# A change to a kernel

A Trainium2 kernel in Tile for eight cores. Each change is traced through the code before it is run; then its result is given, and at the end why.

## The inputs

From the reference program:

~~~python
kernel_name = 'mk_adaln_d1_jaxref_r4_555c22'
~~~

The reference program's inputs, by name, type and shape, before any split over the cores:

~~~text
L0_attn_x: bfloat16 [4, 512, 512]
L0_attn_Wq: bfloat16 [512, 2048]
L0_attn_bq: bfloat16 [2048]
L0_attn_Wk: bfloat16 [512, 2048]
L0_attn_bk: bfloat16 [2048]
L0_attn_Wv: bfloat16 [512, 2048]
L0_attn_bv: bfloat16 [2048]
L0_attn_Wo: bfloat16 [2048, 512]
L0_attn_bo: bfloat16 [512]
L0_ffn_gate_weight: bfloat16 [8, 512]
L0_ffn_w_gate: bfloat16 [8, 352, 512]
L0_ffn_w_up: bfloat16 [8, 352, 512]
L0_ffn_w_down: bfloat16 [8, 512, 352]
L0_ffn_sw_gate: bfloat16 [704, 512]
L0_ffn_sw_up: bfloat16 [704, 512]
L0_ffn_sw_down: bfloat16 [512, 704]
L0_c: bfloat16 [4, 512]
L0_wmod: bfloat16 [512, 3072]
~~~

## The kernel

This version passes the check below.

~~~python
from contextlib import ExitStack
import concourse.bass as bass
from concourse import mybir
from concourse.libnrt import PhysicalAddress, get_dma_mask_from_physical, logical_to_physical_core_id
BF = mybir.dt.bfloat16
F32 = mybir.dt.float32
I32 = mybir.dt.int32
ACT = mybir.ActivationFunctionType
ALU = mybir.AluOpType
AX = mybir.AxisListType
PSUM = bass.MemoryType.PSUM
ALL = [list(range(8))]
MESH = ("core_a", "core_b", "hbm")
P = 128
def phys_of(arm, rank):
    lg = arm.logical - arm.logical % 8 + rank
    return logical_to_physical_core_id(lg, arm.node_id_4, trn_type="TRN2")
def route(arm, rank):
    phys = phys_of(arm, rank)
    pa = PhysicalAddress.from_phys(phys, node_id=arm.node_id_4)
    return dict(pid=pa.pnc, routing_id=pa.rid, dma_engine_mask=get_dma_mask_from_physical(arm.pa.phys, phys))
def engines(arm, src, dst):
    return bin(get_dma_mask_from_physical(phys_of(arm, src), phys_of(arm, dst))).count("1")
def input_shard_spec():
    return {
        "L0_attn_x": (("core_a", "core_b"), None, None),
        "L0_c": (("core_a", "core_b"), None),
        "L0_attn_Wq": (None, "hbm"),
        "L0_attn_bq": ("hbm",),
        "L0_attn_Wk": (None, "hbm"),
        "L0_attn_bk": ("hbm",),
        "L0_attn_Wv": (None, "hbm"),
        "L0_attn_bv": ("hbm",),
        "L0_ffn_w_gate": (MESH, None, None),
        "L0_ffn_w_up": (MESH, None, None),
        "L0_ffn_w_down": (MESH, None, None),
        "L0_ffn_sw_gate": (MESH, None),
        "L0_ffn_sw_up": (MESH, None),
        "L0_ffn_sw_down": (None, MESH),
    }
def kernel(tc, ins, outs):
    nc = tc.nc
    out = outs[0]
    x_d = ins["L0_attn_x"]
    wq_d, wk_d, wv_d, wo_d = (ins["L0_attn_" + k] for k in ("Wq", "Wk", "Wv", "Wo"))
    bq_d, bk_d, bv_d, bo_d = (ins["L0_attn_" + k] for k in ("bq", "bk", "bv", "bo"))
    gw_d = ins["L0_ffn_gate_weight"]
    wmod_d, c_d = ins["L0_wmod"], ins["L0_c"]
    pid_s = nc.sync.partition_id()
    pid_v = nc.vector.partition_id()
    pid_g = nc.gpsimd.partition_id()
    SC = 1.0 / (128.0 ** 0.5)
    with ExitStack() as top:
        top.enter_context(tc.manual_schedule())
        pool = lambda name, bufs=1, **k: top.enter_context(tc.tile_pool(name=name, bufs=bufs, **k))
        per = pool("per")
        dram = pool("drm", space=bass.MemoryType.DRAM)
        w8 = pool("w8")
        xpool = pool("x2p")
        bab = pool("bab")
        px_ = pool("pexp", bufs=3)
        sp = pool("small", bufs=8)
        dp = pool("diag", bufs=2)
        pA = pool("pA", bufs=3, space=PSUM)
        pT = pool("pT", bufs=2, space=PSUM)
        pO = pool("pO", bufs=2, space=PSUM)
        pY = pool("pY", bufs=1, space=PSUM)
        gu = [[per.tile([P, 8, 2, 440], BF, name="gu%d%d" % (a, z)) for z in range(2)] for a in range(2)]
        wd = per.tile([P, 8, 3, 512], BF, name="wd")
        wdr = dram.tile([8, 56, 512], BF, name="wdr")
        grow = dram.tile([1, 512], F32, name="grow")
        cwr = dram.tile([1, 1024], BF, name="cwr")
        recd = dram.tile([4, 512, 512], BF, name="recd")
        wdc = per.tile([112, 4, 512], BF, name="wdc")
        ident = per.tile([P, P], BF, name="ident")
        maskb = per.tile([P, 512], BF, name="maskb")
        gab = per.tile([P, 512], F32, name="gab")
        gbb = per.tile([P, 512], F32, name="gbb")
        modc = per.tile([P, 16], F32, name="modc")
        col, sg = (per.tile([P, 4], F32, name=nm) for nm in ("col", "sg"))
        hl = per.tile([P, 2, 4], BF, name="hl")
        gwT = per.tile([P, 4, 8], BF, name="gwT")
        sc2 = per.tile([P, 4, 2], BF, name="sc2")
        mh = per.tile([P, 1], F32, name="mh")
        kT = per.tile([P, 8, 512], BF, name="kT")
        vv = per.tile([P, 4, 1024], BF, name="vv")
        kTp = per.tile([P, 8, 512], BF, name="kTp")
        vvp = per.tile([P, 4, 1024], BF, name="vvp")
        qT = per.tile([P, 16, 32, 8], BF, name="qT")
        oT = per.tile([P, 16, 256], BF, name="oT")
        xp = per.tile([P, 2, 512], BF, name="xp")
        one1 = per.tile([1, P], BF, name="one1")
        cxs = ExitStack()
        late = []
        def flush():
            while late:
                late.pop(0)()
        class Unit:
            def __init__(self, pr, u):
                self.pr, self.u = pr, u
                self.kk, self.vv = (kT, vv) if pr < 4 else (kTp, vvp)
                self.ib = 1 if u else 0
                self.heads = (2 * pr, 2 * pr + 1) if u == 0 else (2 * pr + u - 1,)
                self.nz = len(self.heads)
                self.w = 512 if u else 256
            def logits(self):
                w = self.w
                self.s = s = pA.tile([P, 512], F32, name="s", tag="a")
                for z, h in enumerate(self.heads):
                    nc.tensor.matmul(s[:, z * w:(z + 1) * w], lhsT=qT[:, h, self.ib * 16:(self.ib + 1) * 16, :].rearrange("p a b -> p (a b)"),
                                     rhs=self.kk[:, h % 8, 0:w], start=True, stop=True)
            def rowmax(self):
                self.nm = sp.tile([P, 2], F32, name="nm", tag="nm")
                w = self.w
                for z in range(self.nz):
                    x = self.s[:, z * w:(z + 1) * w]
                    nc.vector.tensor_tensor_reduce(out=x, in0=x, in1=maskb[:, 512 - w:512], scale=-1.0, scalar=3e38, op0=ALU.add, op1=ALU.min,
                                                   accum_out=self.nm[:, z:z + 1])
            def exps(self):
                self.sm = sp.tile([P, 2], F32, name="sm", tag="sm")
                self.p = px_.tile([P, 512], BF, name="p", tag="p")
                w = self.w
                for z in range(self.nz):
                    nc.scalar.activation(self.p[:, z * w:(z + 1) * w], self.s[:, z * w:(z + 1) * w], ACT.Exp, scale=-1.0, bias=self.nm[:, z:z + 1], accum_out=self.sm[:, z:z + 1])
            def recip(self):
                self.rs = sp.tile([P, 2], F32, name="rs", tag="rs")
                nc.vector.reciprocal(self.rs[:, 0:self.nz], self.sm[:, 0:self.nz])
            def diag(self):
                self.dg = dp.tile([P, 2, P], BF, name="dg", tag="dg")
                for z in range(self.nz):
                    nc.vector.tensor_scalar(out=self.dg[:, z, :], in0=ident[:], scalar1=self.rs[:, z:z + 1], scalar2=None, op0=ALU.mult)
            def turn(self):
                self.t = pT.tile([P, 512], F32, name="t", tag="t")
                self.blocks, at = [], 0
                for q in range(4):
                    f = 64 if (q + 1) * P % self.w == 0 else 0
                    nc.tensor.matmul(self.t[:, at:at + P - f], lhsT=self.p[:, q * P:(q + 1) * P], rhs=self.dg[:, q * P // self.w, f:P], start=True, stop=True)
                    self.blocks.append((f, at, at + P - f))
                    at += P - f
            def turned(self, copy):
                self.ts = px_.tile([P, 448], BF, name="ts", tag="ts")
                n = self.blocks[-1][2]
                copy(self.ts[:, 0:n], self.t[:, 0:n])
            def values(self):
                nsb = self.w // P
                if self.u < 2:
                    Unit.o = pO.tile([P, 2, P], F32, name="o", tag="o")
                for z, h in enumerate(self.heads):
                    for sb in range(nsb):
                        f, a0, a1 = self.blocks[z * nsb + sb]
                        nc.tensor.matmul(Unit.o[:, h % 2, f:P], lhsT=self.vv[:, sb, (h % 8) * P:(h % 8 + 1) * P], rhs=self.ts[:, a0:a1],
                                         start=(sb == 0), stop=(sb == nsb - 1))
            def valued(self):
                if self.u != 1:
                    nc.scalar.copy(oT[:, 2 * self.pr:2 * self.pr + 2, self.ib * P:(self.ib + 1) * P], Unit.o[:])
        with ExitStack() as ph1:
            ppool = lambda name, bufs=1, **k: ph1.enter_context(tc.tile_pool(name=name, bufs=bufs, **k))
            b4 = ppool("b4")
            e = ppool("early")
            cT = e.tile([P, 4], BF, name="cT")
            with nc.allow_non_contiguous_dma(reason="small"):
                nc.scalar.dma_start(out=cT[:], in_=c_d[0].rearrange("(n p) -> p n", p=P))
                bkc = e.tile([P, 8], BF, name="bkc")
                bqc = e.tile([P, 8], BF, name="bqc")
            xs = bab.tile([P, 4, 512], BF, name="xs", tag="bA")
            xv = x_d[0].rearrange("(n p) d -> p n d", p=P)
            for z in ((0, 1), (1, 2), (2, 4)):
                nc.sync.dma_start(out=xs[:, z[0]:z[1], :], in_=xv[:, z[0]:z[1], :])
            wmv = wmod_d.rearrange("(n p) f -> p n f", p=P)
            def load_wm(g, tag):
                w = (bab if tag == "bB" else b4).tile([P, 4, 512], BF, name="wm%d" % g, tag=tag)
                nc.sync.dma_start(out=w[:], in_=wmv[:, :, g * 512:(g + 1) * 512])
                return w
            wm0 = load_wm(0, "bB")
            wm1 = load_wm(1, "bC")
            wk = w8.tile([P, 4, 1024], BF, name="wk", tag="wA")
            wv = w8.tile([P, 4, 1024], BF, name="wv", tag="wB")
            wq = w8.tile([P, 4, 1024], BF, name="wq", tag="wC")
            wkv = wk_d.rearrange("(n p) f -> p n f", p=P)
            nc.sync.dma_start(out=wk[:, :, 0:256], in_=wkv[:, :, 0:256])
            nc.sync.dma_start(out=wk[:, :, 256:1024], in_=wkv[:, :, 256:1024])
            with nc.allow_non_contiguous_dma(reason="small"):
                nc.sync.dma_start(out=bkc[:], in_=bk_d.rearrange("(n p) -> p n", p=P))
            nc.sync.dma_start(out=wq[:], in_=wq_d.rearrange("(n p) f -> p n f", p=P))
            nc.sync.dma_start(out=wv[:], in_=wv_d.rearrange("(n p) f -> p n f", p=P))
            nc.gpsimd.memset(ident[:], 0.0)
            nc.gpsimd.affine_select(out=ident[:], in_=ident[:], compare_op=ALU.not_equal, fill=1.0, base=0,
                                    pattern=[[-1, P]], channel_multiplier=1)
            nc.gpsimd.memset(mh[:], -0.5)
            nc.gpsimd.memset(maskb[:, 0:256], 0.0)
            nc.gpsimd.memset(one1[:], 1.0)
            it = e.tile([P, 1], I32, name="it")
            it2 = e.tile([P, 1], I32, name="it2")
            nc.gpsimd.iota(it[:], pattern=[[0, 1]], base=0, channel_multiplier=1)
            si = e.tile([P, 256], BF, name="si")
            nc.gpsimd.iota(si[:], pattern=[[1, 256]], base=0, channel_multiplier=0, allow_small_or_imprecise_dtypes=True)
            zero = qT[:, 0:2].rearrange("p a b c -> p (a b c)")
            nc.vector.memset(zero, 0.0)
            heat = pY.tile([P, 512], F32, name="heat", tag="y")
            def warm(n):
                for _ in range(n):
                    nc.tensor.matmul(heat[:], lhsT=zero[:, 0:P], rhs=zero, start=True, stop=True)
            warm(10)
            cf = e.tile([P, 4], F32, name="cf")
            ce = e.tile([P, 4], F32, name="ce")
            stats = e.tile([P, 4, 6], F32, name="stats")
            mv = e.tile([P, 4, 2], F32, name="mv")
            rstd = e.tile([P, 4], F32, name="rstd")
            xn = b4.tile([P, 4, 512], BF, name="xn", tag="bD")
            hT = e.tile([P, 4, 512], BF, name="hT")
            def mod_parts(w, pool, tag):
                ps = pool.tile([P, 4, 2], F32, name="pmc", tag=tag)
                for m in range(4):
                    for k in range(4):
                        nc.tensor.matmul(ps[:, m, :], lhsT=w[:, k, m * P:(m + 1) * P], rhs=sc2[:, k, :], start=(k == 0), stop=(k == 3))
                return ps
            def mod_cols(w, slot, plus1):
                ps = mod_parts(w, pO, "o")
                dst = modc[:, slot * 4:slot * 4 + 4]
                def evac():
                    nc.vector.tensor_reduce(out=dst, in_=ps[:], axis=AX.X, op=ALU.add)
                    if plus1:
                        nc.vector.tensor_scalar(out=dst, in0=dst, scalar1=plus1, scalar2=None, op0=ALU.add)
                return evac
            def mod_rows(w, dst, half, pool, tag, row=None):
                ps = mod_parts(w, pool, tag)
                def signs():
                    nc.vector.tensor_reduce(out=col[:], in_=ps[:], axis=AX.X, op=ALU.add)
                    nc.vector.tensor_scalar(out=sg[:], in0=col[:], scalar1=0.0, scalar2=0.5, op0=ALU.is_ge, op1=ALU.subtract)
                    nc.vector.scalar_tensor_tensor(out=col[:], in0=col[:], scalar=2.0, in1=sg[:], op0=ALU.mult, op1=ALU.mult)
                late.append(signs)
                yield
                flush()
                nc.gpsimd.tensor_scalar(out=col[:], in0=col[:], scalar1=0.25, scalar2=2.0 * half, op0=ALU.max, op1=ALU.mult)
                nc.gpsimd.tensor_tensor(out=col[:], in0=col[:], in1=sg[:], op=ALU.mult)
                if row is not None:
                    with nc.allow_non_contiguous_dma(reason="small"):
                        nc.sync.dma_start(out=row[0].rearrange("(m p) -> p m", p=P), in_=col[:])
                    nc.sync.dma_start(out=dst[:], in_=row[:].to_broadcast([P, 512]))
                    return
                nc.gpsimd.tensor_copy(hl[:, 0, :], col[:])
                nc.gpsimd.tensor_tensor(out=hl[:, 1, :], in0=col[:], in1=hl[:, 0, :], op=ALU.subtract)
                yield
                yield
                yield
                bc = pool.tile([P, 512], F32, name="bc", tag=tag)
                for m in range(4):
                    for q in range(2):
                        nc.tensor.matmul(bc[:, m * P:(m + 1) * P], lhsT=hl[:, q, m:m + 1].to_broadcast([P, P]), rhs=ident[:], start=(q == 0), stop=(q == 1))
                late.append(lambda: nc.scalar.copy(dst[:], bc[:]))
                yield
            if True:
                nc.scalar.activation(ce[:], cT[:], ACT.Tanh, scale=0.5)
                nc.gpsimd.tensor_scalar(out=ce[:], in0=ce[:], scalar1=0.5, scalar2=0.5, op0=ALU.mult, op1=ALU.add)
                nc.gpsimd.tensor_tensor(out=cf[:], in0=ce[:], in1=cT[:], op=ALU.mult)
                nc.gpsimd.tensor_copy(sc2[:, :, 0], cf[:])
                nc.gpsimd.tensor_tensor(out=sc2[:, :, 1], in0=cf[:], in1=sc2[:, :, 0], op=ALU.subtract)
                for z in range(2):
                    for n in (2 * z, 2 * z + 1):
                        nc.vector.bn_stats(out=stats[:, n, :], in_=xs[:, n, :])
                    for n in (2 * z, 2 * z + 1):
                        nc.vector.bn_aggr(out=mv[:, n, :], in_=stats[:, n, :])
                    zz = slice(2 * z, 2 * z + 2)
                    nc.vector.tensor_scalar(out=rstd[:, zz], in0=mv[:, zz, 1], scalar1=1e-5, scalar2=None, op0=ALU.add)
                    nc.gpsimd.tensor_tensor(out=rstd[:, zz], in0=rstd[:, zz], in1=mh[:].to_broadcast([P, 2]), op=ALU.pow)
                warm(6)
                ev = [mod_cols(wm0, 0, 0.0)]
                warm(2)
                ev.append(mod_cols(wm1, 1, 1.0))
                for n in range(4):
                    nc.vector.tensor_scalar(out=xn[:, n, :], in0=xs[:, n, :], scalar1=mv[:, n, 0:1], scalar2=rstd[:, n:n + 1],
                                            op0=ALU.subtract, op1=ALU.mult)
                    if n > 1:
                        ev[n - 2]()
                for hc in range(4):
                    tp = (pT if hc < 2 else pA).tile([P, 512], BF, name="tp", tag="t" if hc < 2 else "a")
                    for n in range(4):
                        nc.tensor.transpose(tp[:, n * P:(n + 1) * P], xn[:, n, hc * P:(hc + 1) * P], ident[:])
                    if hc % 2 == 0:
                        nc.vector.tensor_scalar(out=hT[:, hc, :], in0=tp[:], scalar1=modc[:, 4 + hc:5 + hc], scalar2=modc[:, hc:hc + 1],
                                                op0=ALU.mult, op1=ALU.add)
                    else:
                        nc.scalar.activation(hT[:, hc, :], tp[:], ACT.Identity, bias=modc[:, hc:hc + 1], scale=modc[:, 4 + hc:5 + hc])
                nc.vector.tensor_scalar(out=it2[:], in0=it[:], scalar1=3, scalar2=3, op0=ALU.arith_shift_right, op1=ALU.logical_shift_left)
                tf = e.tile([P, 2], F32, name="tf")
                nc.vector.tensor_tensor(out=it2[:], in0=it2[:], in1=it[:], op=ALU.add)
                nc.vector.tensor_copy(tf[:, 0:1], it2[:])
                nc.vector.tensor_scalar(out=tf[:, 1:2], in0=tf[:, 0:1], scalar1=8.0, scalar2=None, op0=ALU.add)
                tj = e.tile([P, 1], F32, name="tj")
                nc.vector.tensor_copy(tj[:], tf[:, bass.ds(pid_v % 2, 1)])
                nc.vector.tensor_scalar(out=maskb[:, 256:512], in0=si[:], scalar1=tj[:], scalar2=-1e30, op0=ALU.is_gt, op1=ALU.mult)
                with nc.allow_non_contiguous_dma(reason="small"):
                    nc.gpsimd.dma_start(out=bqc[:], in_=bq_d.rearrange("(n p) -> p n", p=P))
                bvb = e.tile([P, 1024], BF, name="bvb")
                nc.gpsimd.dma_start(out=bvb[:], in_=bv_d.rearrange("(o f) -> o f", o=1).to_broadcast([P, 1024]))
                bkf = e.tile([P, 8], F32, name="bkf")
                bqf = e.tile([P, 8], F32, name="bqf")
                bqs = e.tile([P, 8], F32, name="bqs")
                nc.vector.tensor_copy(bkf[:], bkc[:])
                nc.vector.tensor_copy(bqf[:], bqc[:])
                nc.vector.tensor_scalar(out=bqs[:], in0=bqc[:], scalar1=SC, scalar2=None, op0=ALU.mult)
            hTr = e.tile([P, 2, 4, 256], BF, name="hTr")
            jg = pid_g % 2
            nc.gpsimd.tensor_copy(hTr[:, 0], hT[:, :, bass.ds(jg * 256, 256)])
            nc.gpsimd.tensor_copy(hTr[:, 1], hT[:, :, bass.ds(256 - jg * 256, 256)])
            raws = []
            for a in range(2):
                wr, ws = ins["L0_ffn_" + ("w_gate", "w_up")[a]], ins["L0_ffn_" + ("sw_gate", "sw_up")[a]]
                raw = bab.tile([P, 4, 512], BF, name="raw%d" % a, tag="b" + "AB"[a])
                raws.append(raw)
                nc.sync.dma_start(out=raw[:, 0:2, :], in_=wr[0, 0:256].rearrange("(n p) h -> p n h", p=P))
                nc.sync.dma_start(out=raw[0:96, 2, :], in_=wr[0, 256:352])
                nc.sync.dma_start(out=raw[96:128, 2, :], in_=ws[0:32])
                nc.sync.dma_start(out=raw[0:56, 3, :], in_=ws[32:88])
            rawd = b4.tile([P, 4, 512], BF, name="rawd", tag="bC")
            nc.sync.dma_start(out=rawd[:, :, 0:352], in_=ins["L0_ffn_w_down"][0].rearrange("(n p) f -> p n f", p=P))
            nc.sync.dma_start(out=rawd[:, :, 352:440], in_=ins["L0_ffn_sw_down"].rearrange("(n p) f -> p n f", p=P))
            gwr = e.tile([8, 512], BF, name="gwr")
            nc.gpsimd.dma_start(out=gwr[:], in_=gw_d[:, :])
            xr = x_d[0].rearrange("(i r z) d -> i r z d", i=2, r=16)
            for ib in range(2):
                nc.sync.dma_start(out=xp[:, ib, :], in_=xr[ib][:, bass.ds((pid_s % 2) * 8, 8), :])
            cx = cxs.enter_context(tc.collective(
                replica_groups=ALL, sems=9,
                shared_outs=[kTp[:], vvp[:], wd[:], wdr[:]] + [gu[a][z][:] for a in range(2) for z in range(2)]))
            def swap(i, dst, src):
                for arm in tc.SwitchCoreId([mybir.EngineType.Pool]):
                    to = route(arm, (arm.logical % 8) ^ 1)
                    cx.remote_dma(dst[:].rearrange("p a b -> p (a b)"), src[:].rearrange("p a b -> p (a b)"), remote_sem=cx.sems[i], **to)
            for h in range(8):
                ps = pA.tile([P, 512], F32, name="pk", tag="a")
                for k in (0, 1, 2, 3):
                    nc.tensor.matmul(ps[:], lhsT=wk[:, k, h * P:(h + 1) * P], rhs=hT[:, k, :], start=(k == 0), stop=(k == 3))
                nc.scalar.activation(kT[:, h, :], ps[:], ACT.Identity, bias=bkf[:, h:h + 1])
            wov = wo_d.rearrange("(z n p) f -> z p n f", p=P, z=2)
            wo0 = w8.tile([P, 8, 512], BF, name="wo0", tag="wA")
            nc.sync.dma_start(out=wo0[:], in_=wov[bass.ds(pid_s % 2, 1)].squeeze(0))
            swap(0, kTp, kT)
            waits = []
            def gather_gu(hz, mg, si_):
                for a in range(2):
                    pool, tag = ((pT, "t"), (pT, "t"), (pY, "y"), (pO, "o"))[2 * hz + a]
                    tp = pool.tile([P, 2, 512], BF, name="tp2", tag=tag)
                    for z in range(2):
                        for n in range(4):
                            w = 128 if n < 3 else 56
                            nc.tensor.transpose(tp[:, z, n * P:n * P + w], raws[a][0:w, n, (2 * hz + z) * P:(2 * hz + z + 1) * P], ident[0:w, 0:w])
                    def send(a=a, tp=tp):
                        if a:
                            nc.vector.tensor_copy(mg[:, 2 * a:2 * a + 2], tp[:, :, 0:440])
                        else:
                            nc.scalar.copy(mg[:, 2 * a:2 * a + 2], tp[:, :, 0:440])
                        inc = cx.remote_dma_broadcast_einops(gu[a][hz][:].rearrange("p r k f -> p r (k f)"), mg[:, 2 * a:2 * a + 2].rearrange("p k f -> p (k f)"),
                                                             remote_sem=cx.sems[si_ + a], repeat="R p f -> S p R f")
                        waits.append((cx.sems[si_ + a], inc, gu[a][hz][:]))
                    late.append(send)
                    yield
            def values(n, cc, pool, tag):
                ps = pool.tile([P, 512], F32, name="pv", tag=tag)
                for k in range(4):
                    nc.tensor.matmul(ps[:], lhsT=hT[:, k, n * P:(n + 1) * P], rhs=wv[:, k, cc * 512:(cc + 1) * 512], start=(k == 0), stop=(k == 3))
                late.append(lambda: nc.vector.tensor_tensor(out=vv[:, n, cc * 512:(cc + 1) * 512], in0=ps[:], in1=bvb[:, cc * 512:(cc + 1) * 512], op=ALU.add))
            def queries(half):
                for c2 in range(4):
                    ps = (pA, pY, pO)[half + half * (c2 % 2)].tile([P, 2, 8, 32], F32, name="pq", tag="ayo"[half + half * (c2 % 2)])
                    for z in range(2):
                        cb = 2 * c2 + z
                        for k in range(4):
                            nc.tensor.matmul(ps[:, z].rearrange("p a b -> p (a b)"), lhsT=wq[:, k, cb * P:(cb + 1) * P], rhs=hTr[:, half, k, :],
                                             start=(k == 0), stop=(k == 3))
                    def evac(c2=c2, ps=ps):
                        dst = qT[:, half * 8:half * 8 + 8]
                        for z in range(2):
                            cb = 2 * c2 + z
                            if c2 % 2:
                                nc.vector.tensor_scalar(out=dst[:, :, :, cb], in0=ps[:, z], scalar1=bqf[:, cb:cb + 1], scalar2=SC, op0=ALU.add, op1=ALU.mult)
                            else:
                                nc.scalar.activation(dst[:, :, :, cb], ps[:, z], ACT.Identity, bias=bqs[:, cb:cb + 1], scale=SC)
                    late.append(evac)
                    yield
            for _ in queries(0):
                flush()
            mgu0 = b4.tile([P, 4, 440], BF, name="mgu0", tag="bD")
            for _ in gather_gu(0, mgu0, 2):
                flush()
            values(0, 0, pO, "o")
            wo = [wo0[:, h, :] for h in range(8)]
            def landed(i, dst):
                for arm in tc.SwitchCoreId([mybir.EngineType.Pool]):
                    cx.wait_inc(cx.sems[i], bin(route(arm, (arm.logical % 8) ^ 1)["dma_engine_mask"]).count("1"), acquire=[dst[:]])
            def rest():
                for n, cc in ((1, 0), (0, 1), (1, 1)):
                    values(n, cc, pO, "o")
                    yield
                landed(0, kTp)
                for i, (n, cc) in enumerate(((2, 0), (3, 0), (2, 1), (3, 1))):
                    values(n, cc, *((pO, "o") if i % 2 else (pY, "y")))
                    yield
                swap(1, vvp, vv)
                wm2 = load_wm(2, "bD")
                mdw = w8.tile([P, 8, 512], BF, name="mdw", tag="wB")
                md = mdw[:, 0:4]
                nc.sync.dma_start(out=mdw[:, 4:8, :], in_=wmv[:, :, 4 * 512:5 * 512])
                wm4 = mdw[:, 4:8]
                for _ in queries(1):
                    yield
                rest.w35 = w35 = w8.tile([P, 8, 512], BF, name="w35", tag="wC")
                nc.sync.dma_start(out=w35[:, 0:4, :], in_=wmv[:, :, 3 * 512:4 * 512])
                wm3 = w35[:, 0:4]
                landed(1, vvp)
                mgu1 = xpool.tile([P, 4, 440], BF, name="mgu1", tag="x2")
                yield from gather_gu(1, mgu1, 4)
                nc.sync.dma_start(out=kT[:, 6, :], in_=bo_d.rearrange("(o f) -> o f", o=1).to_broadcast([P, 512]))
                wov1 = wov[bass.ds((pid_s + 1) % 2, 1)].squeeze(0)
                for z in range(2):
                    w = bab.tile([P, 4, 512], BF, name="wo1%d" % z, tag="b" + "AB"[z])
                    nc.sync.dma_start(out=w[:], in_=wov1[:, 4 * z:4 * z + 4, :])
                    wo.extend(w[:, h, :] for h in range(4))
                for n in range(4):
                    w = 128 if n < 3 else 56
                    tp = (pO if n % 2 else pY).tile([P, 512], BF, name="tp3", tag="yo"[n % 2])
                    for z in range(4):
                        nc.tensor.transpose(tp[0:w, z * P:(z + 1) * P], rawd[:, z, n * P:n * P + w], ident[:])
                    late.append(lambda n=n, w=w, tp=tp: nc.vector.tensor_copy(md[0:w, n, :], tp[0:w, :]))
                    if n % 2:
                        yield
                inc = cx.remote_dma_broadcast_einops(wd[:].rearrange("p r a f -> p r (a f)"), md[:, 0:3, :].rearrange("p a f -> p (a f)"), remote_sem=cx.sems[6], repeat="R p f -> S p R f")
                waits.append((cx.sems[6], inc, wd[:]))
                inc = cx.remote_dma_broadcast_einops(wdr[:], md[0:56, 3, :], remote_sem=cx.sems[7], repeat="R p f -> S R p f")
                waits.append((cx.sems[7], inc, wdr[:]))
                tp = pT.tile([P, 4, 8], BF, name="tpg", tag="t")
                for k in range(4):
                    nc.tensor.transpose(tp[:, k, :], gwr[:, k * P:(k + 1) * P], ident[0:8, 0:8])
                late.append(lambda: nc.vector.tensor_copy(gwT[:], tp[:]))
                yield from mod_rows(wm2, gab, 1.0, pO, "o")
                late.append(mod_cols(wm4, 3, 1.0))
                yield
                late.append(mod_cols(wm3, 2, 0.0))
                yield
            units = [Unit(pr, 0) for pr in range(4)] + [Unit(pr, u) for pr in range(4) for u in (1, 2)]
            units += [Unit(pr, 0) for pr in range(4, 8)] + [Unit(pr, u) for pr in range(4, 8) for u in (1, 2)]
            NU = len(units)
            def step(k):
                at = lambda i: units[i] if 0 <= i < NU else None
                if at(k + 4):
                    at(k + 4).logits()
                if at(k + 1):
                    at(k + 1).recip()
                if at(k + 2):
                    at(k + 2).exps()
                if at(k + 3):
                    at(k + 3).rowmax()
                if at(k + 1):
                    at(k + 1).diag()
                flush()
                if at(k - 2):
                    at(k - 2).values()
                if at(k):
                    at(k).turn()
                if at(k - 2):
                    at(k - 2).valued()
                if at(k):
                    at(k).turned(nc.scalar.copy if k < 10 or k > 18 or k % 3 else nc.vector.tensor_copy)
            fill = rest()
            HALF = 18
            def project(acc, ib, heads):
                for h in heads:
                    nc.tensor.matmul(acc[:], lhsT=oT[:, h, ib * P:(ib + 1) * P], rhs=wo[h], start=(h == 0), stop=(h == 15))
            acc0 = None
            for k in range(-4, HALF + 1):
                if k < 0:
                    next(fill, None)
                step(k)
                if k >= 0:
                    next(fill, None)
                if k >= 11:
                    if acc0 is None:
                        acc0 = pY.tile([P, 512], F32, name="acc0", tag="y")
                    project(acc0, 0, (2 * k - 22, 2 * k - 21))
            for _ in fill:
                flush()
            flush()
        wm5 = rest.w35[:, 4:8]
        nc.sync.dma_start(out=wm5, in_=wmv[:, :, 5 * 512:6 * 512])
        with ExitStack() as ph3:
            ppool = lambda name, bufs=1, **k: ph3.enter_context(tc.tile_pool(name=name, bufs=bufs, reuse_waits="tile", **k))
            F = ppool("ffn")
            g1 = ppool("g1", bufs=3)
            gl = ppool("gl", bufs=29)
            x2 = xpool.tile([P, 2, 512], F32, name="x2", tag="x2")
            guc = F.tile([P, 4, 2, 4, 2, 56], BF, name="guc")
            stats = F.tile([P, 2, 6], F32, name="st2")
            mv = F.tile([P, 2, 2], F32, name="mv2")
            rstd = F.tile([P, 2], F32, name="rstd2")
            xn = F.tile([P, 2, 512], BF, name="xn2")
            h2 = F.tile([P, 4, 256], BF, name="h2")
            cwb = F.tile([P, 2, 8, P], BF, name="cwb")
            def head(ib):
                acc = acc0
                if ib:
                    acc = head.acc
                    yield
                    project(acc, 1, (14, 15))
                    yield
                tmp = kT[:, 2 * ib:2 * ib + 2, :].rearrange("p a b -> p (a b)").bitcast(F32)
                nc.vector.tensor_tensor(out=tmp, in0=acc[:], in1=gab[:], op=ALU.mult)
                if ib:
                    yield
                (nc.gpsimd if ib else nc.vector).tensor_tensor(out=x2[:, ib, :], in0=x2[:, ib, :] if ib else res0, in1=tmp, op=ALU.add)
                yield
                if ib:
                    yield
                nc.vector.bn_stats(out=stats[:, ib, :], in_=x2[:, ib, :])
                if ib:
                    yield
                nc.vector.bn_aggr(out=mv[:, ib, :], in_=stats[:, ib, :])
                nc.vector.tensor_scalar(out=rstd[:, ib:ib + 1], in0=mv[:, ib, 1:2], scalar1=1e-5, scalar2=None, op0=ALU.add)
                nc.gpsimd.tensor_tensor(out=rstd[:, ib:ib + 1], in0=rstd[:, ib:ib + 1], in1=mh[:], op=ALU.pow)
                yield
                nc.vector.tensor_scalar(out=xn[:, ib, :], in0=x2[:, ib, :], scalar1=mv[:, ib, 0:1], scalar2=rstd[:, ib:ib + 1],
                                        op0=ALU.subtract, op1=ALU.mult)
                yield
                if ib:
                    yield
                    yield
                for q in range(2):
                    tp = (pT if ib else pA).tile([P, 2, P], BF, name="tph", tag="t" if ib else "a")
                    for z in range(2):
                        nc.tensor.transpose(tp[:, z, :], xn[:, ib, (2 * q + z) * P:(2 * q + z + 1) * P], ident[:])
                    for z in range(2):
                        hc = 2 * q + z
                        dst = h2[:, hc, ib * P:(ib + 1) * P]
                        if q:
                            nc.vector.tensor_scalar(out=dst, in0=tp[:, z, :], scalar1=modc[:, 12 + hc:13 + hc], scalar2=modc[:, 8 + hc:9 + hc],
                                                    op0=ALU.mult, op1=ALU.add)
                        else:
                            nc.scalar.activation(dst, tp[:, z, :], ACT.Identity, bias=modc[:, 8 + hc:9 + hc], scale=modc[:, 12 + hc:13 + hc])
                yield
                if ib:
                    yield
                lg = pT.tile([P, 8], F32, name="lg", tag="t")
                for k in range(4):
                    nc.tensor.matmul(lg[:], lhsT=h2[:, k, ib * P:(ib + 1) * P], rhs=gwT[:, k, :], start=(k == 0), stop=(k == 3))
                T = lambda nm, w, dt=F32: F.tile([P, w], dt, name="%s%d" % (nm, ib))
                pr_, nmx, zs, top8, sel, cw = T("prb", 8), T("nmx", 1), T("zs", 1), T("top8", 8), T("sel", 8), T("cw", 8, BF)
                nc.vector.tensor_reduce(out=nmx[:], in_=lg[:], axis=AX.X, op=ALU.max, negate=True)
                nc.scalar.activation(pr_[:], lg[:], ACT.Exp, bias=nmx[:], accum_out=zs[:])
                yield
                nc.vector.reciprocal(zs[:], zs[:])
                nc.vector.tensor_scalar(out=pr_[:], in0=pr_[:], scalar1=zs[:], scalar2=None, op0=ALU.mult)
                if ib:
                    yield
                nc.vector.max(out=top8[:], in_=pr_[:])
                nc.vector.scalar_tensor_tensor(out=sel[:], in0=pr_[:], scalar=top8[:, 1:2], in1=pr_[:], op0=ALU.is_ge, op1=ALU.mult)
                nc.vector.tensor_scalar(out=zs[:], in0=top8[:, 0:1], scalar1=top8[:, 1:2], scalar2=1e-20, op0=ALU.add, op1=ALU.add)
                if ib:
                    yield
                nc.vector.reciprocal(zs[:], zs[:])
                nc.vector.tensor_scalar(out=cw[:], in0=sel[:], scalar1=zs[:], scalar2=None, op0=ALU.mult)
                yield
                yield
                if ib:
                    with nc.allow_non_contiguous_dma(reason="small"):
                        nc.sync.dma_start(out=cwr[0].rearrange("(e p) -> p e", p=P), in_=cw[:])
                    nc.sync.dma_start(out=cwb[:, 1].rearrange("p e t -> p (e t)"), in_=cwr[:].to_broadcast([P, 1024]))
                    return
                for q in range(2):
                    cps = pT.tile([P, 4, P], F32, name="cps", tag="t")
                    for z in range(4):
                        nc.tensor.matmul(cps[:, z, :], lhsT=cw[:, 4 * q + z:4 * q + z + 1].to_broadcast([P, P]), rhs=ident[:], start=True, stop=True)
                    nc.scalar.copy(cwb[:, ib, 4 * q:4 * q + 4, :], cps[:])
                yield
            chunks = [(a, 3) for a in range(4)] + [(r, k) for r in range(8) for k in range(3)]
            NC_ = len(chunks)
            def hidden(ib, idx):
                r, k = chunks[idx]
                M = 128 if k < 3 else 112
                hidden.n += 1
                wide = hidden.wide and hidden.n % 2
                ps = ((pT if ib else pO) if wide else pA).tile([P, 2, P], F32, name="gup", tag=("t" if ib else "o") if wide else "a")
                for a in range(2):
                    for hc in range(4):
                        if k < 3:
                            w = gu[a][hc // 2][:, r, hc % 2, k * P:(k + 1) * P]
                        else:
                            w = guc[:, r, a, hc].rearrange("p a b -> p (a b)")
                        nc.tensor.matmul(ps[0:M, a, :], lhsT=w, rhs=h2[:, hc, ib * P:(ib + 1) * P], start=(hc == 0), stop=(hc == 3))
                s = g1.tile([P, P], F32, name="sil", tag="sil")
                nc.scalar.activation(s[0:M, :], ps[0:M, 0, :], ACT.Tanh, scale=0.5)
                nc.vector.scalar_tensor_tensor(out=s[0:M, :], in0=s[0:M, :], scalar=1.0, in1=ps[0:M, 0, :], op0=ALU.add, op1=ALU.mult)
                g = gl.tile([P, P], BF, name="gg", tag="gg")
                def product():
                    nc.vector.tensor_tensor(out=g[0:M, :], in0=ps[0:M, 1, :], in1=s[0:M, :], op=ALU.mult)
                    if k < 3:
                        n = 128 if k < 2 else 96
                        nc.gpsimd.tensor_tensor(out=g[0:n, :], in0=g[0:n, :], in1=cwb[0:n, ib, r, :], op=ALU.mult)
                if hidden.last:
                    hidden.last()
                hidden.last = product
                return g
            hidden.last, hidden.n, hidden.wide = None, 0, True
            def down(y, idx, g, c0, c1):
                r, k = chunks[idx]
                M = 128 if k < 3 else 112
                nc.tensor.matmul(y[:, 0:c1 - c0], lhsT=g[0:M, :], rhs=wd[:, r, k, c0:c1] if k < 3 else wdc[:, r, c0:c1],
                                 start=(idx == 0), stop=(idx == NC_ - 1))
            pend = []
            y0 = pY.tile([P, 512], F32, name="y0", tag="y")
            def chunk0(lag):
                if chunk0.next < NC_:
                    pend.append((chunk0.next, hidden(0, chunk0.next)))
                    chunk0.next += 1
                while len(pend) > lag:
                    idx, g = pend.pop(0)
                    down(y0, idx, g, 0, 512)
            chunk0.next = 0
            h0 = head(0)
            h1 = head(1)
            LAG = 6
            def residual(dst, ib):
                nc.gpsimd.tensor_tensor(out=dst, in0=kT[:, 6, :], in1=gab[:], op=ALU.mult)
                nc.gpsimd.tensor_tensor(out=dst, in0=dst, in1=xp[:, ib, :], op=ALU.add)
            res0 = kT[:, 4:6, :].rearrange("p a b -> p (a b)").bitcast(F32)
            residual(res0, 0)
            late.append(lambda: next(h0))
            for sem, inc, dst in waits[0:4]:
                cx.wait_inc(sem, inc, acquire=[dst])
            def gucs():
                for a in range(2):
                    for z in range(2):
                        for par in range(2):
                            nc.gpsimd.tensor_copy(guc[:, :, a, 2 * z:2 * z + 2, par, :],
                                                  gu[a][z][:].rearrange("p (r b) k f -> p r b k f", b=2)[:, :, par, :, 384:440])
                            if par:
                                yield
            gc = gucs()
            for _ in range(3):
                next(gc)
            for k in range(HALF + 1, NU + 2):
                step(k)
                late.append(lambda: next(h0, 0))
                if k > 19:
                    next(gc, 0)
                if k == 24:
                    residual(x2[:, 1, :], 1)
                if k == 19:
                    head.acc = pA.tile([P, 512], F32, name="acc1", tag="a")
                project(head.acc, 1, ((0, 1, 2), (3, 4, 5), (6, 7, 8), (9,), (10, 11), (12, 13), ())[k - 19])
                if k >= 22:
                    chunk0(8)
            flush()
            for sem, inc, dst in waits[4:]:
                cx.wait_inc(sem, inc, acquire=[dst])
            for q in range(2):
                nc.sync.dma_start(out=wdc[q * 56:(q + 1) * 56, :, :], in_=wdr[:].rearrange("(a b) p f -> b p a f", b=2)[q])
            for z, src in enumerate((vvp, vv)):
                nc.sync.dma_start(out=recd[2 * z:2 * z + 2].rearrange("b t f -> (b t f)").rearrange("(p f) -> p f", p=P),
                                  in_=src[:].rearrange("p a f -> p (a f)"))
            cxs.close()
            hidden.wide = True
            while next(h0, 0) is None or next(h1, 0) is None:
                chunk0(LAG)
            gbm = mod_rows(wm5, gbb, 0.5, pT, "t", grow)
            while chunk0.next < NC_:
                flush()
                next(gbm, 0)
                chunk0(LAG)
            ov = out.rearrange("b (i t) h -> i b t h", i=2)
            rv = recd[:].rearrange("b (i t) h -> i b t h", i=2)
            recv = recd[:].rearrange("b (i r j c) h -> b i r j c h", i=2, r=16, j=2)
            ob = w8.tile([P, 2, 512], BF, name="ob", tag="wC")
            with tc.collective(replica_groups=ALL, shared_outs=[recd[:]], sems=3) as cc:
                def send(i, ib, c0, c1, y):
                    w = c1 - c0
                    nc.vector.tensor_tensor(out=gab[:, c0:c1], in0=y[:, 0:w], in1=gbb[:, c0:c1], op=ALU.mult)
                    done = (nc.vector if ib else nc.gpsimd).tensor_tensor(out=ob[:, ib, c0:c1], in0=gab[:, c0:c1], in1=x2[:, ib, c0:c1], op=ALU.add)
                    for arm in tc.SwitchCoreId([mybir.EngineType.Pool]):
                        me = arm.logical % 8
                        cc.remote_dma(recv[me // 2, ib, :, me % 2, :, c0:c1], ob[:, ib, c0:c1], remote_sem=cc.sems[i], **route(arm, 0))
                        if me == 0:
                            cc.wait_inc(cc.sems[i], sum(engines(arm, r, 0) for r in range(8)), acquire=[rv[ib][:, :, c0:c1]])
                    return done
                def store(ib, c0, c1, after=None):
                    with tc.If(pid_s == 0):
                        st = nc.sync.dma_start(out=ov[ib][:, :, c0:c1], in_=rv[ib][:, :, c0:c1])
                        if after is not None:
                            tc.add_manual_dep(st.ins, after.ins.name, mybir.DependencyInfo(mybir.DependencyClass.Sync, mybir.DependencyReason.DATA))
                ya = pO.tile([P, 256], F32, name="ya", tag="o")
                yb = pO.tile([P, 256], F32, name="yb", tag="o")
                gs = []
                done = 0
                for idx in range(NC_):
                    gs.append(hidden(1, idx))
                    flush()
                    next(gbm, 0)
                    if pend:
                        chunk0(max(0, len(pend) - 1))
                        if not pend:
                            send(0, 0, 0, 512, y0)
                    else:
                        for _ in range(2):
                            if done < idx - 4:
                                down(ya, done, gs[done], 0, 256)
                                done += 1
                hidden.last()
                early = 9
                for idx in range(early):
                    down(yb, idx, gs[idx], 256, 512)
                while done < NC_:
                    down(ya, done, gs[done], 0, 256)
                    done += 1
                store(0, 0, 512)
                send(1, 1, 0, 256, ya)
                for idx in range(early, NC_):
                    down(yb, idx, gs[idx], 256, 512)
                store(1, 0, 256, send(2, 1, 256, 512, yb))
                store(1, 256, 512)
~~~

## The check

Each version is built for the chip and then run in the instruction-level simulator with its race detector on. The run must end, and the outputs must be finite and agree with the reference within bounds. A version can fail by a data race, a semaphore race, a deadlock, NaN or inf, wrong values, a read of memory that it has not written, or a refusal by the build. The simulator fills memory that was never written with NaN and refuses most reads of bytes that still belong to an earlier tile. Tile gives a tile its slot at its first write; tiles of one tag take their slots in the order in which the code first writes them, while other ready work may be reordered; a deadlock over slots is found when the kernel is built.

## Change 1, to the kernel above

~~~diff
--- before.py
+++ after.py
@@ -520,8 +520,8 @@
                 nc.vector.tensor_scalar(out=xn[:, ib, :], in0=x2[:, ib, :], scalar1=mv[:, ib, 0:1], scalar2=rstd[:, ib:ib + 1],
                                         op0=ALU.subtract, op1=ALU.mult)
                 yield
-                if ib:
-                    yield
+                yield
+                if ib:
                     yield
                 for q in range(2):
                     tp = (pT if ib else pA).tile([P, 2, P], BF, name="tph", tag="t" if ib else "a")
@@ -646,8 +646,8 @@
                 if k == 19:
                     head.acc = pA.tile([P, 512], F32, name="acc1", tag="a")
                 project(head.acc, 1, ((0, 1, 2), (3, 4, 5), (6, 7, 8), (9,), (10, 11), (12, 13), ())[k - 19])
-                if k >= 22:
-                    chunk0(8)
+                if k >= 23:
+                    chunk0(10)
             flush()
             for sem, inc, dst in waits[4:]:
                 cx.wait_inc(sem, inc, acquire=[dst])
~~~

### Trace

1. The diff, hunk by hunk.
   - Hunk 1, in `head(ib)` between `xn` and the `tph` transposes: one `yield` becomes unconditional. `head(1)` keeps two extra yields there, while `head(0)` gains one. The later stages that move touch `tph` (pA "a"), `h2`, `lg` and `cps` (pT "t") and `cwb`.
   - Hunk 2: `chunk0` starts at k = 23 instead of 22, with lag 10 instead of 8. It touches `pend`, `gup` (pO "o" or pA "a"), `sil`, `gg` and `y0`.

2. When does `head(0)` reach each stage? NU = 4+8+4+8 = 24, so `range(HALF + 1, NU + 2)` is k = 19..25. The first `next(h0)` runs in the flush of step 19, and each loop end appends one more. Resume 1 is at step 19 (x2), 2 at 20 (stats, rstd), 3 at 21 (xn). Resume 4 at step 22 is now empty. Resume 5 at 23 does transposes and h2, 6 at 24 does lg and Exp, 7 at 25 runs through cw. Resume 8, in the final `flush()`, is empty. Resume 9 does `cps` and `cwb`.

3. Does `hidden(0, 0)` read `h2` before it is written? It is called by `chunk0(10)` at k = 23, after `step(23)`, whose flush ran resume 5. All four `hc` slices are written there for ib = 0. One iteration earlier it would have read unwritten bytes; `if k >= 23:` moved with the yield and closes that.

4. Is `cwb[:, 0]` read before resume 9, which falls outside the loop? Calls at k = 23, 24, 25 take idx 0, 1, 2. These are (0,3), (1,3), (2,3), and `if k < 3:` skips the `cwb` multiply for them. After that, `while next(h0, 0) is None or next(h1, 0) is None:` runs resume 9 first. It writes both q halves and yields None, so h1 is not advanced; then `chunk0(LAG)` takes idx 3, also k = 3. The second test gets 0 from h0 and starts h1, and idx 4 = (0,0) follows. Its product is deferred to the call for idx 5. Every `cwb` read follows its write in program order, so Tile sees the dependency.

5. Does h1 shift relative to the chunks? Formerly four chunks preceded h1's first resume (k = 22..25). Now it is three plus one from the extra while trip, again four. `head(1)` still needs the same number of resumes, so `chunk0.next` at its stages is unchanged. In particular, `project(acc, 1, (14, 15))` still follows step 25's `valued()`.

6. Can the pO order deadlock? Units 18, 20, 22 open `Unit.o` at steps 20, 22, 24 and are copied out at 21, 23, 25. Say step 20 takes slot B and step 22 takes A. At k = 23 `hidden.n` = 1 is odd, hence wide: tag "o", slot B, free since step 21's copy. Step 24 takes A, freed by step 23's copy. At k = 25 n = 3 takes B; hidden 0's last reader, `product`, was emitted inside the n = 2 call at k = 24. n = 5 in the while loop finds A released by step 25's `valued()`. No wait points forward.

7. For pA, the last `s` (unit 23) is written at step 19 and last read by `exps` at step 21. `acc1` holds one slot until h1. The two `tph` tiles at step 23 take the other two, and n = 2 at k = 24 follows them. The order `acc1`, tph, tph, n = 2 is the old one, and step 23's evacuations precede the k = 24 request.

8. For pT, `lg` formerly sat between t22 and t23. Now the order is t22, t23, lg, cps, cps. t22 and t23 are copied by `turned` in steps 22 and 23. `lg` is read by the max and Exp of resume 6, before either `cps` is written. The pT transposes of `head(1)` come later and find both `cps` copies emitted.

9. Does lag 10 overfill anything? `pend` reaches only 3 in the loop, so neither 8 nor 10 triggers `down`. The while loop's LAG = 6 starts `down(y0, 0, …)` at seven entries, as before. `y0` in pY still follows `acc0`'s read at step 19. `gl` (29) and `g1` (3) see the same tile sequence.

10. Is `guc` complete for k = 3 chunks? Three `next(gc)` precede the loop and the fourth pair comes at k = 20, well before k = 23.

11. Weighing: nothing found breaks. Arithmetic is identical and only placement moves. The riskiest access is `cwb[0:n, ib, r, :]` after the late `cps`; the `(a, 3)` chunks first and the `next(h0, 0)` in the `while` test, which runs resume 9 before `chunk0(LAG)`, close it. The forecast is a pass.

Verdict before the run: it passes the check (chance of passing: 95 in 100).

### Result

The version passed the check.

## Why change 1 passed

A near version read memory that it had not written, or went out of bounds:

~~~text
concourse.bass_interp.WorkerFailure: Worker process crashed during simulation: 1 (exit code 1), 2 (exit code 1), 4 (exit code 1), 5 (exit code 1), 6 (exit code 1), 7 (exit code 1)
Worker 1 raised RuntimeError: Attempt to read data for sbuf tensor h2_3277 (id: 198) accessed memory that's potentially conflicting with
- hT_222 (line 210, id: 49)
(The other workers' errors are in this exception's `raised`, and on stderr.)
~~~

From that version to this one:

~~~diff
--- before.py
+++ after.py
@@ -647,6 +647,6 @@
                     head.acc = pA.tile([P, 512], F32, name="acc1", tag="a")
                 project(head.acc, 1, ((0, 1, 2), (3, 4, 5), (6, 7, 8), (9,), (10, 11), (12, 13), ())[k - 19])
-                if k >= 22:
-                    chunk0(8)
+                if k >= 23:
+                    chunk0(10)
             flush()
             for sem, inc, dst in waits[4:]:
~~~

The place most likely to break is the first read of `h2`. The added `yield` in `head` moves the transposes and the `h2` writes of `head(0)` from the flush of step 22 to that of step 23. `hidden(0, 0)` uses `rhs=h2[:, hc, ib * P:(ib + 1) * P]`, so it must be called after them. `if k >= 23:` keeps this: `chunk0` first runs after `step(23)`, whose `flush()` has written all four `hc` slices for ib = 0.

The near version differs only in `if k >= 22:` with `chunk0(8)`. There `step(22)` runs the empty resume, and the first chunk reads `h2` unwritten. The message names `h2_3277` conflicting with `hT_222`: the bytes still belonged to the earlier tile of the closed phase. The original kernel also had `k >= 22`, protected because its `h2` writes came at step 22.

The lag is not the cause: at most 4 entries gather in the loop under either start, so neither 8 nor 10 is exceeded. The deciding rule is the check's own, that most reads of bytes still belonging to an earlier tile are refused, the read of `h2` here among them; the resume count comes from the code. A chip run of the near version is not run; from the code its first chunk would use stale data.

The trace in hindsight. The forecast was right. Step 3 decided it, resting on step 2's resume count: resume 4 at step 22 is empty and resume 5 at step 23 writes `h2`. Step 3 also foresaw the near version's fault. Step 11 ranked the `cwb` read as riskiest, while the near run broke at `h2`, which step 3 had closed. The recounts hold: 3 chunks in the loop and one more before `head(1)` starts make 4, and `guc` is complete at k = 20. The pass settles the slot-order doubts of steps 6 to 8, since a deadlock over slots is found when the kernel is built.

To carry over. When a `yield` is added to a generator that is resumed once per loop trip, recount which trip now writes each tile, and check that the first reader's start condition moves by the same number of trips.
